# A change to a kernel

A Trainium2 kernel in raw Bass. Each change is traced through the code before it is run; then its result is given, and at the end why.

## The inputs

The reference program's inputs, by name, type and shape:

~~~text
L0_attn_a_x: float32 [32, 256, 128]
L0_attn_a_qn_w: float32 [128]
L0_attn_a_qn_b: float32 [128]
L0_attn_a_q_w: float32 [128, 128]
L0_attn_a_q_b: float32 [128]
L0_attn_a_kvn_w: float32 [128]
L0_attn_a_kvn_b: float32 [128]
L0_attn_a_kv_w: float32 [128, 256]
L0_attn_a_kv_b: float32 [256]
L0_attn_a_out_w: float32 [128, 128]
L0_attn_a_out_b: float32 [128]
L0_attn_a_ln_w: float32 [8]
L0_attn_a_ln_b: float32 [8]
L0_attn_a_rh_w: float32 [128, 1]
L0_attn_a_rh_b: float32 [1]
L0_attn_b_mem: float32 [64, 128]
L0_attn_b_wq: float32 [128, 128]
L0_attn_b_wk: float32 [128, 128]
L0_attn_b_wv: float32 [128, 128]
L0_attn_b_wo: float32 [128, 128]
L0_attn_b_w1: float32 [512, 128]
L0_attn_b_b1: float32 [512]
L0_attn_b_w2: float32 [128, 512]
L0_attn_b_b2: float32 [128]
L0_attn_b_lin1: float32 [128, 128]
L0_attn_b_lin2: float32 [128, 128]
L0_attn_b_alpha: float32 []
L0_attn_b_theta: float32 []
L0_ffn_W_r: float32 [128, 128]
L0_ffn_W_k: float32 [128, 128]
L0_ffn_W_v: float32 [128, 128]
L0_ffn_mu_r: float32 [128]
L0_ffn_mu_k: float32 [128]
~~~

## The kernel

This version passes the check below. Parts that the changes do not touch are left out, as marked.

~~~python
from contextlib import ExitStack
import numpy as np
import concourse.bass as bass
from concourse import mybir
ALU = mybir.AluOpType
ACT = mybir.ActivationFunctionType
AX = mybir.AxisListType
F32 = mybir.dt.float32
BF16 = mybir.dt.bfloat16
F16 = mybir.dt.float16
I32 = mybir.dt.int32
P = 128
T = 256
NT = T // P
# ... lines 15 to 17 left out
EPS = 1e-5
UN = 4
NEWTON = 3
SHIFT_ROW = 6 * HD
PM = 64
W = 64
H2, HD2 = 4, 32
HID = 512
NC = HID // P
KEYS = PM + P
def phase_a(nc, dram, B, held):
    ctx = ExitStack()
    def sb(name, shape, dt=F32):
        return ctx.enter_context(nc.sbuf_tensor("a_" + name, shape, dt))
    def ps(name, shape):
        return ctx.enter_context(nc.psum_tensor("a_" + name, shape, F32))
    ident = sb("ident", [P, P])
    wcat = sb("wcat", [P, 3 * P + 2])
    owp = sb("owp", [P, NG, P])
    wr_t, wk_t, wv_t = sb("wr_t", [P, P]), sb("wk_t", [P, P]), sb("wv_t", [P, P])
# ... lines 38 to 45 left out
    idle = sb("idle", [P, 1])
    fold = sb("fold", [P, 4])
    X = sb("X", [P, UN, NT, P])
    st6, mv = sb("st6", [P, NT, 6]), sb("mv", [P, NT, 2])
# ... lines 50 to 69 left out
    FZ, FZT = sb("FZ", [P, NT, P]), sb("FZT", [P, 1 + T])
    DZ, XR, XK, KR, KA = (sb(n, [P, T]) for n in ("DZ", "XR", "XK", "KR", "KA"))
    TH, GV, X2 = sb("TH", [P, NT, P]), sb("GV", [P, NT, P]), sb("X2", [P, 2, NT, P])
    psS = [ps(f"psS{i}", [P, NT, T]) for i in range(2)]
    psE = [ps(f"psE{i}", [P, 2, T]) for i in range(2)]
    psV, psA, psB, psC = (ps(n, [P, 512]) for n in ("psV", "psA", "psB", "psC"))
# ... lines 76 to 78 left out
    S = {n: semaphore(n) for n in """
        zeros fold_q foldw bias_ps bias fold mhalf qcols kcols ones_v
        stats affine rstd z zT_ps zT rrecip rr proj0_ps proj1_ps y0 y1 v0 v1 rad0 rad1 radsum radclip radsq erad
        cosed sined rot sum8 centred square var8 vareps hrstd normed normedT_ps q1 kh kl qh qr qm ql
        scores_ps max mxT_ps mT mh ml vx xo
        expt_ps exp pv_ps ot srecip on outp_ps x1
        fstats faffine frstd fz fzT_ps fzT dz xr xk kr_ps krelu th kact v_ps gv x2""".split()}
    def ring(name, n):
        return [semaphore(f"{name}{i}") for i in range(n)]
    const_in, init_in = ring("const_in", 1)[0], ring("init_in", 1)[0]
# ... lines 89 to 91 left out
    FIRST = 9
    TURNS = (B - FIRST - 1) // UN
    block = ctx.enter_context(nc.Block())
    def steps(eng, body):
        for c in range(B + FIRST):
            body(0, c)
    def on(c, lag):
        return 0 <= c - lag < B
    def count(name, j, c, lag, per=1, back=0):
        return max(j * (UN * per) + per * (c - lag + 1) - back, 0) if isinstance(j, int) and c - lag < B else \
            per * B if c - lag >= B else j * (UN * per) + per * (c - lag + 1) - back
    def wait(eng, name, j, c, lag, per=1, back=0):
        n = count(name, j, c, lag, per, back)
        if not isinstance(n, int) or n > 0:
            eng.wait_ge(S[name], n)
    def count_dma(sems, j, c, lag, dmas=1):
# ... lines 108 to 111 left out
    def wait_dma(eng, sems, j, c, lag, dmas=1):
        n = count_dma(sems, j, c, lag, dmas)
        if not isinstance(n, int) or n > 0:
            eng.wait_ge(sems[(c - lag) % len(sems)], n)
# ... lines 116 to 127 left out
    def _(sp):
        for dst, src in CONSTS:
            sp.dma_start(dst, src).then_inc(const_in, 16)
        sp.wait_ge(S["zeros"], 6)
        for dst, src in INITS:
# ... lines 133 to 136 left out
        def body(j, c):
# ... lines 138 to 200 left out
    def _(pe):
# ... lines 202 to 222 left out
        def body(j, c):
# ... lines 224 to 304 left out
    def _(act):
        act.wait_ge(S["mhalf"], 1)
        def load(j, c):
            wait(act, "xo", j, c, UN)
            act.dma_start(X[:, c % UN, :, :], dram["x"][bass.ds(j * UN + c, 1), :, :].rearrange("b (t p) d -> p (b t) d", p=P)).then_inc(x_in[c % UN], 16)
# ... lines 310 to 316 left out
        def body(j, c):
            for p in range(NP):
# ... lines 319 to 347 left out
                if p == 4 and on(c, 8):
                    b = c - 8
                    wait(act, "x2", j, c, 8)
                    dst = dram["x2"][bass.ds(j * UN + b, 1), :, :].rearrange("b (t p) d -> p (b t) d", p=P)
# ... lines 352 to 372 left out
    def _(dve):
# ... lines 374 to 390 left out
        nc.vector.tensor_tensor(ebias[:], psA[:, 0:3 * P], ebias[:], ALU.add).then_inc(S["bias"], 1)
# ... lines 392 to 395 left out
        def stats(j, c, lag, names, src, s6, m2):
            for t in range(NT):
                nc.vector.bn_stats(s6[:, t, :], src[:, t, :]).then_inc(S[names], 1)
            wait(dve, names, j, c, lag, per=2 * NT, back=NT)
            nc.vector.memset(idle[:], 0.0)
            for t in range(NT):
                nc.vector.bn_aggr(m2[:, t, :], s6[:, t, :]).then_inc(S[names], 1)
            wait(dve, names, j, c, lag, per=2 * NT)
# ... lines 404 to 417 left out
        def body(j, c):
            for p in range(NP):
# ... lines 420 to 441 left out
                        nc.vector.tensor_scalar(s12[:, 0, :], mv[:, :, 1], EPS, None, ALU.add).then_inc(S["affine"], 1)
                        nc.vector.tensor_scalar(s12[:, 1, :], mv[:, :, 1], 1.0 + EPS, EPS * EPS, ALU.mult, ALU.add).then_inc(S["affine"], 1)
# ... lines 444 to 461 left out
                if p == 2:
                    if on(c, 8):
# ... lines 464 to 469 left out
                        nc.vector.scalar_tensor_tensor(out=X2[:, (c - 8) % 2, :, :], in0=GV[:], scalar=0.5, in1=X1[:, (c - 8) % 2, :, :],
                                                       op0=ALU.mult, op1=ALU.add).then_inc(S["x2"], 1)
                if p == 3:
                    if on(c, 7):
# ... lines 474 to 480 left out
                        nc.vector.tensor_scalar(fs[:], fmv[:, :, 1], EPS, None, ALU.add).then_inc(S["faffine"], 1)
                    if on(c, 1):
                        wait(dve, "kh", j, c, 1)
                        nc.vector.tensor_tensor(KP[:, 1, :], psB[:, T:2 * T], KP[:, 0, :], ALU.subtract).then_inc(S["kl"], 1)
                    if on(c, 7):
                        wait(dve, "frstd", j, c, 7)
                        wait(dve, "fzT_ps", j, c, 8)
                        for t in range(NT):
                            z = nc.vector.tensor_scalar(FZ[:, t, :], x1[:, t, :], fmv[:, t, 0:1], fs[:, t:t + 1], ALU.subtract, ALU.mult)
                        z.then_inc(S["fz"], 1)
                if p == 5 and on(c, 0):
# ... lines 492 to 502 left out
                    wait(dve, "erad", j, c, 0, per=2, back=1)
                    nc.vector.tensor_scalar(erad[:], erad[:], EPS, None, ALU.mult).then_inc(S["erad"], 1)
# ... lines 505 to 507 left out
                if p == 7:
                    if on(c, 7):
                        for name, dst, col in (("xr", XR, 4), ("xk", XK, 5)):
                            wait(dve, "dz", j, c, 7)
                            wait(dve, "kr_ps", j, c, 8)
                            nc.vector.scalar_tensor_tensor(out=dst[:], in0=DZ[:], scalar=vecs[:, col:col + 1], in1=FZT[:, 0:T],
                                                           op0=ALU.mult, op1=ALU.add).then_inc(S[name], 1)
                if p == 7 and on(c, 0):
                    wait(dve, "rot", j, c, 0)
                    nc.vector.reduce_sum(sm[:], YS[:].rearrange("p t (g e) -> p (t g) e", e=HD), AX.X).then_inc(S["sum8"], 1)
# ... lines 518 to 523 left out
    def _(pool):
        pool.wait_ge(const_in, 16 * len(CONSTS))
        pool.wait_ge(S["mhalf"], 1)
        pool.wait_ge(S["ones_v"], 1)
        pool.wait_ge(S["bias"], 1)
        pool.wait_ge(init_in, 16 * len(INITS))
        def body(j, c):
            if on(c, 0):
                wait(pool, "affine", j, c, 0, per=2)
                s = s12[:].rearrange("p a t -> p (a t)")
                nc.gpsimd.tensor_tensor(s, s, mhalf[:, 0:2 * NT], ALU.pow).then_inc(S["rstd"], 1)
# ... lines 535 to 538 left out
                nc.gpsimd.tensor_tensor(ON[:], OT[:, (c - 7) % 2, :, :], RS[:], ALU.mult).then_inc(S["on"], 1)
# ... lines 540 to 547 left out
            if on(c, 4):
# ... lines 549 to 552 left out
                nc.gpsimd.tensor_tensor(MP[:, 1, :], MT[:], MP[:, 0, :], ALU.subtract).then_inc(S["ml"], 1)
# ... lines 554 to 564 left out
            if on(c, 1):
# ... lines 566 to 568 left out
                nc.gpsimd.tensor_tensor(Q2[:], Q1[:], QP[:, 0, :], ALU.subtract).then_inc(S["qr"], 1)
# ... lines 570 to 572 left out
                nc.gpsimd.tensor_tensor(QP[:, 2, :], Q2[:], QP[:, 1, :], ALU.subtract).then_inc(S["ql"], 1)
# ... lines 574 to 579 left out
            if on(c, 7):
                wait(pool, "fzT", j, c, 7)
                nc.gpsimd.tensor_tensor(DZ[:], FZT[:, 1:1 + T], FZT[:, 0:T], ALU.subtract).then_inc(S["dz"], 1)
# ... lines 583 to 592 left out
            if on(c, 7):
                wait(pool, "krelu", j, c, 7)
                wait(pool, "v_ps", j, c, 8)
                nc.gpsimd.tensor_tensor(KA[:], KR[:], KR[:], ALU.mult).then_inc(S["kact"], 1)
        steps(pool, body)
    return ctx
def phase_b(nc, dram, B, held):
# ... lines 600 to 603 left out
    def sb(name, shape, dt=F32):
        return ctx.enter_context(nc.sbuf_tensor("b_" + name, shape, dt))
    def ps(name, shape):
        return ctx.enter_context(nc.psum_tensor("b_" + name, shape, F32))
    ident, identb = sb("ident", [P, P]), sb("identb", [P, P], BF16)
    wq_t, wk_t, wv_t, wo_t = (sb(n, [P, P]) for n in ("wq_t", "wk_t", "wv_t", "wo_t"))
# ... lines 610 to 622 left out
    idle = sb("idle", [P, 1])
    X = sb("X", [P, 3, NT, P])
    st6, mv, rs = sb("st6", [P, NT, 6]), sb("mv", [P, NT, 2]), sb("rs", [P, NT])
# ... lines 626 to 633 left out
    SW, SWB = sb("SW", [P, 2, T]), sb("SWB", [P, 2, P])
    TH, HH = sb("TH", [P, HID]), sb("HH", [P, 2, HID])
    HT = sb("HT", [P, NC, P])
    ET, ER = sb("ET", [P, 2, P]), sb("ER", [P, 2, P])
    E1 = sb("E1", [P, TILES])
    U, DZ = sb("U", [P, HID]), sb("DZ", [P, 2, HID])
# ... lines 640 to 642 left out
    g1, g2, psZ, psD, psR, psM, psP = (ps(n, [P, 512]) for n in ("g1", "g2", "psZ", "psD", "psR", "psM", "psP"))
# ... lines 644 to 649 left out
    S = {n: semaphore(n) for n in """
        zeros b1a b1b b1c b1d b1e b1f b1g wts pmcols_x pmcols_k
        stats affine rstd z zT_ps zT qk_ps q k v_ps v
        logits_ps max negmax exp recip norm pt_ps pt pv_ps ot wo_ps sw swb
        z1_ps th h2 hT_ps hT pred_ps et etw er_ps er dh_ps u w dz dw2_ps dw1_ps
        db1 upd""".split()}
    def ring(name, n):
        return [semaphore(f"{name}{i}") for i in range(n)]
    const_in, zt_out, sw_out, x_in = ring("const_in", 1)[0], ring("zt_out", UN), ring("sw_out", 2), ring("x_in", 3)
    fin_out = ring("fin_out", 1)[0]
    block = ctx.enter_context(nc.Block())
    def steps(slot):
        for s in range(-4, TILES + 1):
            slot(s)
# ... lines 664 to 667 left out
    def wait_t(eng, name, i):
        if i >= 0:
            eng.wait_ge(S[name], max(min(i, TILES - 1), 1))
    def wait_s(eng, name, b, first=0):
        if b >= first:
            eng.wait_ge(S[name], min(b, N - 1) - first + 1)
    def wait_dma(eng, sems, b):
        n = len(sems)
        if b >= 1:
            eng.wait_ge(sems[b % n], 16 * ((b - (b % n or n)) // n + 1))
# ... lines 678 to 683 left out
    def _(sp):
        sp.wait_ge(S["zeros"], 3)
        for dst, src in CONSTS:
            sp.dma_start(dst, src).then_inc(const_in, 16)
        def load(b):
            wait_s(sp, "z", b - 3)
            sp.dma_start(X[:, b % 3, :, :], dram["x2"][b - 1:b, :, :].rearrange("b (t p) d -> p (b t) d", p=P)).then_inc(x_in[b % 3], 16)
        def slot(s):
            if s % 2 == 0 and 1 <= (s + 8) // 2 < N:
                load((s + 8) // 2)
            if s % 2 == 1:
                b = (s + 3) // 2
                if 1 <= b < N:
                    wait_s(sp, "zT", b)
                    sp.dma_start(dram["zT"][b - 1:b, :, :].rearrange("b p t -> p (b t)"), XT[:, b % UN, PM:PM + T]).then_inc(zt_out[b % UN], 16)
                b = (s - 1) // 2
                if 1 <= b < N:
                    wait_t(sp, "sw", 2 * b + 1)
                    sp.dma_start(dram["swT"][b - 1:b, :, :].rearrange("b p t -> p (b t)"), SW[:, b % 2, :]).then_inc(sw_out[b % 2], 16)
# ... lines 703 to 708 left out
        for i in range(UN):
            sp.wait_ge(zt_out[i], 16 * (B // UN))
        for i in range(2):
            sp.wait_ge(sw_out[i], 16 * (B // 2))
        sp.wait_ge(fin_out, 64)
    @block.tensor
    def _(pe):
        pe.wait_ge(const_in, 16 * len(CONSTS))
# ... lines 717 to 723 left out
        def z1(i):
            b, t = i // 2, i % 2
            wait_s(pe, "zT", b)
# ... lines 727 to 729 left out
        def er(i):
            wait_t(pe, "sw", i + 1)
            nc.tensor.transpose(psER, ET[:, i % 2, :], ident[:]).then_inc(S["er_ps"], 1)
        def scores(i):
# ... lines 734 to 740 left out
            for pair in range(2):
                for blk in range(2):
                    at = PM * (2 * t + blk)
# ... lines 744 to 746 left out
        def dw1(i):
            b, t = i // 2, i % 2
            wait_t(pe, "dz", i)
            nc.tensor.matmul(g1[:], Z[:, b % UN, t, :], DZ[:, t, :], start=(i == 0), stop=(i == TILES - 1), skip_group_check=True).then_inc(S["dw1_ps"], 1)
# ... lines 751 to 774 left out
        def zT(b):
            wait_s(pe, "z", b)
            wait_s(pe, "v", b - 1)
            for t in range(NT):
                mm = nc.tensor.transpose(psM[:, t * P:(t + 1) * P], Z[:, b % UN, t, :], ident[:])
            mm.then_inc(S["zT_ps"], 1)
        def pv(i):
# ... lines 782 to 784 left out
            wait_t(pe, "dz", i - 2)
# ... lines 786 to 790 left out
        def qk(b):
            wait_s(pe, "zT", b)
            nc.tensor.matmul(psM[:, 0:T], wq_t[:], XT[:, b % UN, PM:PM + T], start=True, stop=True)
            nc.tensor.matmul(psM[:, T:2 * T], wk_t[:], XT[:, b % UN, PM:PM + T], start=True, stop=True).then_inc(S["qk_ps"], 1)
        def v(b):
# ... lines 796 to 799 left out
            for n in range(4):
                mm = nc.tensor.matmul(psM[:, n * P:(n + 1) * P], XT[:, b % UN, PM * n:PM * n + P], wv_t[:], start=True, stop=True)
            mm.then_inc(S["v_ps"], 1)
# ... lines 803 to 806 left out
        def slot(s):
# ... lines 808 to 825 left out
            if s % 2 == 1 and seg((s + 3) // 2):
                zT((s + 3) // 2)
# ... lines 828 to 835 left out
        steps(slot)
        wait_t(pe, "db1", TILES - 1)
        nc.tensor.transpose(psM[:, 0:P], DBR[:], ident[:]).then_inc(S["upd"], 1)
        pe.wait_ge(S["upd"], 3)
        for n in range(NC):
            mm = nc.tensor.transpose(psR[:, n * P:(n + 1) * P], W2N[:, n * P:(n + 1) * P], ident[:])
        mm.then_inc(S["upd"], 1)
    @block.scalar
    def _(act):
        act.wait_ge(const_in, 16 * len(CONSTS))
        act.wait_ge(S["wts"], 1)
        def sw(i):
# ... lines 848 to 851 left out
            nc.scalar.activation(SW[:, b % 2, t * P:(t + 1) * P], psER, ACT.Copy).then_inc(S["sw"], 1)
        def qk(b):
            wait_s(act, "qk_ps", b)
            wait_t(act, "logits_ps", 2 * b - 3)
            for h in range(H2):
                rows = slice(HD2 * h, HD2 * h + HD2)
                q = nc.scalar.activation(QT[rows, b % 2, h // 2, :, PM * (h % 2):PM * (h % 2) + PM], psM[rows, 0:T].rearrange("p (i q) -> p i q", i=4),
                                         ACT.Copy, scale=float(HD2) ** -0.5)
# ... lines 860 to 862 left out
            nc.scalar.activation(KT[:, b % 2, PM:PM + T], psM[:, T:2 * T], ACT.Copy).then_inc(S["k"], 1)
        def tanh(i):
            wait_t(act, "z1_ps", i)
            wait_t(act, "w", i - 1)
            nc.scalar.activation(TH[:], psZ[:], ACT.Tanh, scale=0.5).then_inc(S["th"], 1)
        def er(i):
            wait_t(act, "er_ps", i)
            wait_t(act, "dw2_ps", i - 2)
            nc.scalar.activation(ER[:, i % 2, :], psER, ACT.Copy).then_inc(S["er"], 1)
        def hT(i):
            wait_t(act, "hT_ps", i)
            wait_t(act, "pred_ps", i - 1)
            nc.scalar.activation(HT[:].rearrange("p c t -> p (c t)"), psR[:], ACT.Copy).then_inc(S["hT"], 1)
        def exps(i, half):
            wait_t(act, "negmax", i)
            wait_t(act, "pt_ps", i - 2)
            for n in (2 * half, 2 * half + 1):
                e = nc.scalar.activation(PR[:, i % 2, n, :], psL[:, n, :], ACT.Exp, bias=mx[:, i % 2, n:n + 1], accum_out=sm[:, i % 2, n:n + 1])
            if half == 1:
                e.then_inc(S["exp"], 1)
        def pt(i):
            wait_t(act, "pt_ps", i)
            wait_t(act, "pv_ps", i - 1)
            nc.scalar.activation(PT[:].rearrange("p n q -> p (n q)"), psR[:], ACT.Copy).then_inc(S["pt"], 1)
        def zT(b):
# ... lines 888 to 892 left out
            nc.scalar.activation(XT[:, b % UN, PM:PM + T], psM[:, 0:T], ACT.Copy).then_inc(S["zT"], 1)
        def ot(i):
            wait_t(act, "pv_ps", i)
            wait_t(act, "wo_ps", i - 1)
            nc.scalar.activation(OT[:], psPV, ACT.Copy).then_inc(S["ot"], 1)
        def slot(s):
# ... lines 899 to 912 left out
            if s % 2 == 1 and seg((s + 3) // 2):
                zT((s + 3) // 2)
# ... lines 915 to 918 left out
        steps(slot)
    @block.vector
    def _(dve):
# ... lines 922 to 929 left out
        nc.vector.memset(wpm[:, 0:PM], float(B))
        nc.vector.memset(E1[:], 0.0)
        nc.vector.memset(DBR[:], 0.0)
        dve.wait_ge(const_in, 16 * len(CONSTS))
        nc.vector.tensor_copy(b1s[0][:], b1r[:]).then_inc(S["b1a"], 1)
        dve.wait_ge(S["b1a"], 1)
        nc.vector.tensor_tensor(b1rest[:], b1r[:], b1s[0][:], ALU.subtract).then_inc(S["b1b"], 1)
# ... lines 937 to 939 left out
        nc.vector.tensor_tensor(b1s[2][:], b1rest[:], b1s[1][:], ALU.subtract).then_inc(S["b1e"], 1)
        nc.vector.tensor_scalar(b1p[:], b1s[0][:], ident[0:3, 0:1], None, ALU.mult).then_inc(S["b1f"], 1)
        dve.wait_ge(S["b1f"], 1)
        nc.vector.scalar_tensor_tensor(out=b1p[:], in0=b1s[1][:], scalar=ident[0:3, 1:2], in1=b1p[:], op0=ALU.mult, op1=ALU.add).then_inc(S["b1g"], 1)
        dve.wait_ge(S["b1g"], 1)
        dve.wait_ge(S["b1e"], 1)
        nc.vector.scalar_tensor_tensor(out=b1p[:], in0=b1s[2][:], scalar=ident[0:3, 2:3], in1=b1p[:], op0=ALU.mult, op1=ALU.add)
# ... lines 947 to 949 left out
        def v(b):
            wait_s(dve, "v_ps", b)
            wait_t(dve, "pv_ps", 2 * b - 3)
            nc.vector.tensor_copy(V[:, b % 2, :, :].rearrange("p t d -> p (t d)"), psM[:]).then_inc(S["v"], 1)
        def dz(i):
# ... lines 955 to 958 left out
            nc.vector.scalar_tensor_tensor(out=DZ[:, i % 2, :], in0=U[:], scalar=1.0, in1=psD[:], op0=ALU.add, op1=ALU.mult).then_inc(S["dz"], 1)
# ... lines 960 to 968 left out
        def h2(i):
            wait_t(dve, "th", i)
            wait_t(dve, "dw2_ps", i - 2)
            wait_t(dve, "hT_ps", i - 2)
            nc.vector.scalar_tensor_tensor(out=HH[:, i % 2, :], in0=TH[:], scalar=1.0, in1=psZ[:], op0=ALU.add, op1=ALU.mult).then_inc(S["h2"], 1)
        def row_max(i):
            wait_t(dve, "logits_ps", i)
            wait_t(dve, "exp", i - 2)
            nc.vector.reduce_max(mx[:, i % 2, :], psL[:], AX.X).then_inc(S["max"], 1)
            wait_t(dve, "max", i)
            nc.vector.tensor_scalar(mx[:, i % 2, :], mx[:, i % 2, :], -1.0, None, ALU.mult).then_inc(S["negmax"], 1)
        def uw(i):
            wait_t(dve, "h2", i)
            wait_t(dve, "dz", i - 1)
            nc.vector.scalar_tensor_tensor(out=U[:], in0=TH[:], scalar=-1.0, in1=HH[:, i % 2, :], op0=ALU.add, op1=ALU.mult).then_inc(S["u"], 1)
            wait_t(dve, "u", i)
            nc.vector.scalar_tensor_tensor(out=U[:], in0=U[:], scalar=-0.5, in1=TH[:], op0=ALU.mult, op1=ALU.add).then_inc(S["w"], 1)
        def stats(b):
            wait_dma(dve, x_in, b)
            for t in range(NT):
                nc.vector.bn_stats(st6[:, t, :], X[:, b % 3, t, :]).then_inc(S["stats"], 1)
            dve.wait_ge(S["stats"], 4 * (b - 1) + 2)
            nc.vector.memset(idle[:], 0.0)
            for t in range(NT):
                nc.vector.bn_aggr(mv[:, t, :], st6[:, t, :]).then_inc(S["stats"], 1)
            dve.wait_ge(S["stats"], 4 * b)
            nc.vector.tensor_scalar(rs[:], mv[:, :, 1], EPS, None, ALU.add).then_inc(S["affine"], 1)
        def z(b):
# ... lines 997 to 999 left out
            wait_s(dve, "rstd", b, first=1)
            wait_t(dve, "dw1_ps", 2 * (b - UN) + 1)
            for t in range(NT):
                last = nc.vector.tensor_scalar(Z[:, b % UN, t, :], X[:, b % 3, t, :], mv[:, t, 0:1], rs[:, t:t + 1], ALU.subtract, ALU.mult)
            last.then_inc(S["z"], 1)
        def et(i):
# ... lines 1006 to 1012 left out
            if i == 0:
# ... lines 1014 to 1016 left out
                nc.vector.reduce_sum(E1[:, 0:1], e, AX.X).then_inc(S["etw"], 1)
        def slot(s):
            if s % 2 == 1 and seg((s + 1) // 2):
                v((s + 1) // 2)
            if tile(s - 1):
                dz(s - 1)
# ... lines 1023 to 1032 left out
            if s % 2 == 1 and 1 <= (s + 5) // 2 < N:
                stats((s + 5) // 2)
# ... lines 1035 to 1038 left out
        steps(slot)
# ... lines 1040 to 1042 left out
        nc.vector.reduce_sum(db2[:], E1[:], AX.X).then_inc(S["b1d"], 1)
# ... lines 1044 to 1053 left out
        nc.vector.scalar_tensor_tensor(out=B1N[:], in0=psM[:, 0:P].rearrange("p (n r) -> p n r", r=32)[:, :, 0], scalar=step_w[:], in1=B1N[:], op0=ALU.mult, op1=ALU.add)
# ... lines 1055 to 1057 left out
    def _(pool):
        pool.wait_ge(const_in, 16 * len(CONSTS))
        pool.wait_ge(S["wts"], 1)
        def slot(s):
            if s == -2:
                pool.wait_ge(S["zT"], 1)
# ... lines 1064 to 1067 left out
            if s == -1:
                pool.wait_ge(S["v_ps"], 1)
                nc.gpsimd.tensor_copy(XT[:, 0, 0:PM], XT[:, 0, PM:2 * PM]).then_inc(S["pmcols_x"], 1)
                pool.wait_ge(S["logits_ps"], 1)
                nc.gpsimd.tensor_copy(KT[:, 0, 0:PM], KT[:, 0, PM:2 * PM]).then_inc(S["pmcols_k"], 1)
            if tile(s):
                b, t = s // 2, s % 2
                wait_t(pool, "sw", s)
                wait_t(pool, "et", s - 2)
                nc.gpsimd.tensor_tensor(SWB[:, s % 2, :], b2col[:].broadcast_to([P, P]), SW[:, b % 2, t * P:(t + 1) * P], ALU.subtract).then_inc(S["swb"], 1)
            if s % 2 == 1 and 1 <= (s + 5) // 2 < N:
                b = (s + 5) // 2
                wait_s(pool, "affine", b, first=1)
                nc.gpsimd.tensor_tensor(rs[:], rs[:], mhalf[:], ALU.pow).then_inc(S["rstd"], 1)
        steps(slot)
    return ctx
def phase_d(nc, dram, B, held):
    ctx = ExitStack()
    def sb(name, shape, dt=F32):
        return ctx.enter_context(nc.sbuf_tensor("d_" + name, shape, dt))
    def ps(name, shape):
        return ctx.enter_context(nc.psum_tensor("d_" + name, shape, F32))
    ident = sb("ident", [P, P])
    w1n, w2tn, b1n, b2n = sb("w1n", [P, HID]), sb("w2tn", [P, NC, P]), sb("b1n", [P, NC]), sb("b2n", [P, 1])
    b1h = sb("b1h", [P, NC])
    l1_t, l2_t = sb("l1_t", [P, P]), sb("l2_t", [P, P])
    wr_t, wk_t, wv_t = sb("wr_t", [P, P]), sb("wk_t", [P, P]), sb("wv_t", [P, P])
# ... lines 1095 to 1106 stand in the diff
    TH, GV, X4 = sb("TH", [P, NT, P]), sb("GV", [P, NT, P]), sb("X4", [P, 2, NT, P])
    psH = [ps(f"psH{i}", [P, 2, T]) for i in range(2)]
    psO, psG, psM, psF, psK, psV = (ps(n, [P, 512]) for n in ("psO", "psG", "psM", "psF", "psK", "psV"))
    def semaphore(name):
# ... lines 1111 to 1321 stand in the diff
    mel_max = 2595.0 * np.log10(1.0 + 4000.0 / 200.0)
    mel = np.linspace(0.0, mel_max, half, dtype=np.float32)
    scale = np.power(np.float32(10.0), mel / np.float32(2595.0)) - np.float32(1.0)
    fb = np.float32(200.0) * scale / np.float32(1000.0)
    angle = np.arange(tokens, dtype=np.float32)[:, None] * fb[None, :]
    cos, sin = np.cos(angle), np.sin(angle)
    cos = np.tile(np.repeat(cos, 2, axis=1), (1, 2 * H))
    sin = np.tile(np.stack([-sin, sin], axis=-1).reshape(tokens, HD), (1, 2 * H))
    return [np.ascontiguousarray(a.reshape(NT, P, 2 * P).transpose(1, 0, 2), dtype=np.float32) for a in (cos, sin)]
def window_masks():
    q, k = np.arange(P)[:, None] % PM, np.arange(P)[None, :]
    x = np.where((k > q) & (k <= q + W), 0.0, -1e30)
    memory = np.where((k >= PM) & (k - PM <= q), 0.0, -1e30)
    return np.stack([np.tile(x, (1, 4)), np.tile(memory, (1, 4))], axis=1).astype(mybir.dt.np(BF16))
def build(nc, dram, B):
    for phase in (phase_a, phase_b, phase_d):
        held = []
        with phase(nc, dram, B, held):
            pass
        nc.clear_and_free_semaphores(held)
        nc.all_engine_barrier()
def kernel(**inputs):
    import concourse.bacc as bacc
    from concourse.bass_utils import run_bass_kernel_spmd
    a = {k[len("L0_attn_a_"):]: np.asarray(v) for k, v in inputs.items() if k.startswith("L0_attn_a_")}
    m = {k[len("L0_attn_b_"):]: np.asarray(v) for k, v in inputs.items() if k.startswith("L0_attn_b_")}
    f = {k[len("L0_ffn_"):]: np.asarray(v) for k, v in inputs.items() if k.startswith("L0_ffn_")}
    B = a["x"].shape[0]
    cos, sin = rotary_tables(T)
    by_row = lambda v: np.tile(np.repeat(v, NP), 2)
    arrays = {
# ... lines 1353 to 1355 left out
        "W_rT": f["W_r"].T, "W_kT": f["W_k"].T, "W_vT": f["W_v"].T, "mu": np.stack([f["mu_r"], f["mu_k"]], axis=1),
        "ident": np.eye(P, dtype=np.float32), "identb": np.eye(P).astype(mybir.dt.np(BF16)), "cos": cos, "sin": sin,
        "ones16": np.ones((2, NP * T), np.float16), "zeros16": np.zeros((HD, NP * T), mybir.dt.np(BF16)), "maskb": window_masks(),
        "mem": m["mem"], "wq_t": m["wq"].T, "wk_t": m["wk"].T, "wv_t": m["wv"].T, "wo_t": m["wo"].T,
        "w1_t": m["w1"].T, "w2": m["w2"], "w2_t": m["w2"].T, "b1": m["b1"], "b1col": m["b1"].reshape(NC, P).T, "b2": m["b2"],
# ... lines 1361 to 1364 left out
    dram = {k[:-3]: nc.dram_tensor(k, v.shape, mybir.dt.from_np(v.dtype), kind="ExternalInput").ap() for k, v in arrays.items()}
    scratch = {
        "kparts": ([2, 2, 2, P // 2, T], F16), "qparts": ([2, 2, 3, P // 2, T], BF16), "maxrows": ([2, 2, 2, 2 * NP, P], BF16),
        "sums": ([2, 4, NG * T], F32), "recips": ([2, 4, NG * T], F32), "x2": ([B, T, P], F32), "zT": ([B, P, T], F32), "swT": ([B, P, T], F32),
        "w1n": ([P, HID], F32), "w2tn": ([P, HID], F32), "b1n": ([P, NC], F32), "b2n": ([P, 1], F32),
    }
    for name, (shape, dt) in scratch.items():
        dram[name] = nc.dram_tensor(name, shape, dt, kind="Internal").ap()
    dram["out"] = nc.dram_tensor("out", [B, T, P], F32, kind="ExternalOutput").ap()
    build(nc, dram, B)
    return run_bass_kernel_spmd(nc, [arrays], core_ids=[0]).results[0]["out"]
~~~

## The check

Each version is built for the chip and then run in the instruction-level simulator with its race detector on. The run must end, and the outputs must be finite and agree with the reference within bounds. A version can fail by a data race, a semaphore race, a deadlock, NaN or inf, wrong values, a read of memory that it has not written, or a refusal by the build. The simulator fills memory that was never written with NaN and refuses most reads of bytes that still belong to an earlier tile.

## Change 1, to the kernel above

~~~diff
--- before.py
+++ after.py
@@ -1095,12 +1095,12 @@
     mu = sb("mu", [P, 2])
     mhalf = sb("mhalf", [P, NT])
     idle = sb("idle", [P, 1])
-    ZT, SW, X = sb("ZT", [P, 2, T]), sb("SW", [P, 2, T]), sb("X", [P, 2, NT, P])
+    ZT, SW, X = sb("ZT", [P, 3, T]), sb("SW", [P, 3, T]), sb("X", [P, 3, NT, P])
     HT = sb("HT", [P, 2, NC, T])
     OM = sb("OM", [P, T])
     TG = sb("TG", [P, 2, T])
     MA, MB = sb("MA", [P, T]), sb("MB", [P, T])
-    X3 = sb("X3", [P, 2, NT, P])
+    X3 = sb("X3", [P, 3, NT, P])
     st6, mv, rs = sb("st6", [P, NT, 6]), sb("mv", [P, NT, 2]), sb("rs", [P, NT])
     FZ, FZT = sb("FZ", [P, NT, P]), sb("FZT", [P, 1 + T])
     DZ, XR, XK, KR, KA = (sb(n, [P, T]) for n in ("DZ", "XR", "XK", "KR", "KA"))
@@ -1111,211 +1111,243 @@
         held.append(nc.alloc_semaphore(name="d_" + name))
         return held[-1]
     S = {n: semaphore(n) for n in """
-        init h_ps h om_ps om g1_ps g2_ps tg1 tg2 ma mb mc m_ps x3 stats affine rstd fz fzT_ps fzT dz xr xk kr_ps krelu th kact v_ps gv x4""".split()}
+        init h_ps h om_ps om g_ps tg ma mb mc m_ps x3 stats affine rstd fz fzT_ps fzT dz xr xk kr_ps krelu th kact v_ps gv x4""".split()}
     def ring(name, n):
         return [semaphore(f"{name}{i}") for i in range(n)]
-    const_in, in_z, in_s, in_x, out_x = ring("const_in", 1)[0], ring("in_z", 2), ring("in_s", 2), ring("in_x", 2), ring("out_x", 2)
-    FIRST = 3
-    TURNS = (B - UN) // UN
+    const_in, in_z, in_s, in_x, out_x = ring("const_in", 1)[0], ring("in_z", 3), ring("in_s", 3), ring("in_x", 3), ring("out_x", 2)
     block = ctx.enter_context(nc.Block())
-    def steps(eng, body):
-        for c in range(B + FIRST):
-            body(0, c)
-    def on(c, lag):
-        return 0 <= c - lag < B
-    def wait(eng, name, j, c, lag, per=1, back=0):
-        n = per * (c - lag + 1) - back if c - lag < B else per * B
-        if n > 0:
-            eng.wait_ge(S[name], j * (UN * per) + n)
-    def wait_dma(eng, sems, j, c, lag):
-        b, n = c - lag, len(sems)
-        while b >= B:
-            b -= n
+    def steps(body):
+        for c in range(B + 5):
+            body(c)
+    def on(b):
+        return 0 <= b < B
+    def wait(eng, name, b, per=1, back=0):
         if b >= 0:
-            eng.wait_ge(sems[b % n], j * (UN // n * 16) + 16 * (b // n + 1))
+            eng.wait_ge(S[name], per * (min(b, B - 1) + 1) - (back if b < B else 0))
+    def wait_dma(eng, sems, b):
+        if b >= 0:
+            eng.wait_ge(sems[b % len(sems)], 16 * (b // len(sems) + 1))
     CONSTS = [(ident[:], dram["ident"]), (w1n[:], dram["w1n"]), (w2tn[:].rearrange("p c d -> p (c d)"), dram["w2tn"]), (b1n[:], dram["b1n"]), (b2n[:], dram["b2n"]),
               (l1_t[:], dram["lin1_t"]), (l2_t[:], dram["lin2_t"]), (wr_t[:], dram["W_rT"]), (wk_t[:], dram["W_kT"]), (wv_t[:], dram["W_vT"]), (mu[:], dram["mu"])]
     @block.sync
     def _(sp):
         for dst, src in CONSTS:
             sp.dma_start(dst, src).then_inc(const_in, 16)
+        def load_z(b):
+            wait(sp, "h_ps", b - 3, per=NC)
+            sp.dma_start(ZT[:, b % 3, :], dram["zT"][b:b + 1, :, :].rearrange("b p t -> p (b t)")).then_inc(in_z[b % 3], 16)
+        def load_s(b):
+            wait(sp, "g_ps", b - 3)
+            wait(sp, "ma", b - 3)
+            sp.dma_start(SW[:, b % 3, :], dram["swT"][b:b + 1, :, :].rearrange("b p t -> p (b t)")).then_inc(in_s[b % 3], 16)
+        def load_x(b):
+            wait(sp, "x3", b - 3)
+            sp.dma_start(X[:, b % 3, :, :], dram["x2"][b:b + 1, :, :].rearrange("b (t p) d -> p (b t) d", p=P)).then_inc(in_x[b % 3], 16)
+        def store(b):
+            wait(sp, "x4", b)
+            sp.dma_start(dram["out"][b:b + 1, :, :].rearrange("b (t p) d -> p (b t) d", p=P), X4[:, b % 2, :, :]).then_inc(out_x[b % 2], 16)
+        for b in range(2):
+            load_z(b)
+        load_s(0)
+        load_x(0)
+        def body(c):
+            if on(c + 1):
+                load_s(c + 1)
+            if on(c + 1):
+                load_x(c + 1)
+            if on(c - 4):
+                store(c - 4)
+            if on(c + 2):
+                load_z(c + 2)
+        steps(body)
         for i in range(2):
             sp.wait_ge(out_x[i], 16 * (B // 2))
     @block.tensor
     def _(pe):
         pe.wait_ge(const_in, 16 * len(CONSTS))
-        def hidden(j, c, n):
+        def hidden(b, n):
             if n == 0:
-                wait_dma(pe, in_z, j, c, 0)
+                wait_dma(pe, in_z, b)
             if n % 2 == 0:
-                wait(pe, "h", j, c, 1, per=NC, back=NC - 2 - n)
-            nc.tensor.matmul(psH[n // 2][:, n % 2, :], w1n[:, n * P:(n + 1) * P], ZT[:, c % 2, :], start=True, stop=True).then_inc(S["h_ps"], 1)
-        def body(j, c):
-            if on(c, 1):
-                wait(pe, "h", j, c, 1, per=NC)
-                wait(pe, "om", j, c, 2)
+                wait(pe, "h", b - 1, per=NC, back=2 - n)
+            nc.tensor.matmul(psH[n // 2][:, n % 2, :], w1n[:, n * P:(n + 1) * P], ZT[:, b % 3, :], start=True, stop=True).then_inc(S["h_ps"], 1)
+        def out_mem(b):
+            wait(pe, "om", b - 1)
+            for n in range(NC):
+                wait(pe, "h", b, per=NC, back=NC - 1 - n)
+                mm = nc.tensor.matmul(psO[:, 0:T], w2tn[:, n, :], HT[:, b % 2, n, :], start=(n == 0), stop=(n == NC - 1))
+            mm.then_inc(S["om_ps"], 1)
+        def ffn_kr(b):
+            wait(pe, "xk", b)
+            wait(pe, "xr", b)
+            wait(pe, "krelu", b - 1)
+            wait(pe, "th", b - 1)
+            nc.tensor.matmul(psK[:, 0:T], wk_t[:], XK[:], start=True, stop=True)
+            for t in range(NT):
+                mm = nc.tensor.matmul(psK[:, T + t * P:T + (t + 1) * P], XR[:, t * P:(t + 1) * P], wr_t[:], start=True, stop=True)
+            mm.then_inc(S["kr_ps"], 1)
+        def gates(b):
+            wait_dma(pe, in_s, b)
+            wait(pe, "tg", b - 1)
+            nc.tensor.matmul(psG[:, 0:T], l1_t[:], SW[:, b % 3, :], start=True, stop=True)
+            wait(pe, "om", b)
+            nc.tensor.matmul(psG[:, T:2 * T], l2_t[:], OM[:], start=True, stop=True).then_inc(S["g_ps"], 1)
+        def fzT(b):
+            wait(pe, "fz", b)
+            wait(pe, "fzT", b - 1)
+            for t in range(NT):
+                mm = nc.tensor.transpose(psF[:, t * P:(t + 1) * P], FZ[:, t, :], ident[:])
+            mm.then_inc(S["fzT_ps"], 1)
+        def ffn_v(b):
+            wait(pe, "kact", b)
+            wait(pe, "gv", b - 1)
+            for t in range(NT):
+                mm = nc.tensor.matmul(psV[:, t * P:(t + 1) * P], KA[:, t * P:(t + 1) * P], wv_t[:], start=True, stop=True)
+            mm.then_inc(S["v_ps"], 1)
+        def merge(b):
+            wait(pe, "mc", b)
+            wait(pe, "x3", b - 1)
+            for t in range(NT):
+                mm = nc.tensor.transpose(psM[:, t * P:(t + 1) * P], MA[:, t * P:(t + 1) * P], ident[:])
+            mm.then_inc(S["m_ps"], 1)
+        def body(c):
+            if on(c - 1):
+                out_mem(c - 1)
+            if on(c - 3):
+                ffn_kr(c - 3)
+            if on(c - 1):
+                gates(c - 1)
+            if on(c - 2):
+                fzT(c - 2)
+            if on(c):
                 for n in range(NC):
-                    mm = nc.tensor.matmul(psO[:, 0:T], w2tn[:, n, :], HT[:, (c - 1) % 2, n, :], start=(n == 0), stop=(n == NC - 1))
-                mm.then_inc(S["om_ps"], 1)
-            if on(c, 2):
-                wait(pe, "fz", j, c, 2)
-                wait(pe, "fzT", j, c, 3)
-                for t in range(NT):
-                    mm = nc.tensor.transpose(psF[:, t * P:(t + 1) * P], FZ[:, t, :], ident[:])
-                mm.then_inc(S["fzT_ps"], 1)
-            if on(c, 1):
-                wait_dma(pe, in_s, j, c, 1)
-                wait(pe, "tg2", j, c, 2)
-                nc.tensor.matmul(psG[:, 0:T], l1_t[:], SW[:, (c - 1) % 2, :], start=True, stop=True).then_inc(S["g1_ps"], 1)
-            if on(c, 0):
-                hidden(j, c, 0)
-                hidden(j, c, 1)
-            if on(c, 1):
-                wait(pe, "om", j, c, 1)
-                nc.tensor.matmul(psG[:, T:2 * T], l2_t[:], OM[:], start=True, stop=True).then_inc(S["g2_ps"], 1)
-            if on(c, 2):
-                wait(pe, "xk", j, c, 2)
-                wait(pe, "xr", j, c, 2)
-                wait(pe, "th", j, c, 3)
-                nc.tensor.matmul(psK[:, 0:T], wk_t[:], XK[:], start=True, stop=True)
-                for t in range(NT):
-                    mm = nc.tensor.matmul(psK[:, T + t * P:T + (t + 1) * P], XR[:, t * P:(t + 1) * P], wr_t[:], start=True, stop=True)
-                mm.then_inc(S["kr_ps"], 1)
-            if on(c, 0):
-                hidden(j, c, 2)
-                hidden(j, c, 3)
-            if on(c, 1):
-                wait(pe, "mc", j, c, 1)
-                wait(pe, "x3", j, c, 2)
-                for t in range(NT):
-                    mm = nc.tensor.transpose(psM[:, t * P:(t + 1) * P], MA[:, t * P:(t + 1) * P], ident[:])
-                mm.then_inc(S["m_ps"], 1)
-            if on(c, 2):
-                wait(pe, "kact", j, c, 2)
-                wait(pe, "gv", j, c, 3)
-                for t in range(NT):
-                    mm = nc.tensor.matmul(psV[:, t * P:(t + 1) * P], KA[:, t * P:(t + 1) * P], wv_t[:], start=True, stop=True)
-                mm.then_inc(S["v_ps"], 1)
-        steps(pe, body)
+                    hidden(c, n)
+            if on(c - 3):
+                ffn_v(c - 3)
+            if on(c - 1):
+                merge(c - 1)
+        steps(body)
     @block.scalar
     def _(act):
         act.wait_ge(const_in, 16 * len(CONSTS))
         act.wait_ge(S["init"], 1)
         nc.scalar.preload_act_table_set("silu_and_others")
-        def load(j, c):
-            at = bass.ds(j * UN + c, 1)
-            wait(act, "h_ps", j, c, 2, per=NC)
-            act.dma_start(ZT[:, c % 2, :], dram["zT"][at, :, :].rearrange("b p t -> p (b t)")).then_inc(in_z[c % 2], 16)
-        def load_h(j, c):
-            at = bass.ds(j * UN + (c - 1), 1)
-            b = c - 1
-            wait(act, "ma", j, c, 3)
-            wait(act, "g1_ps", j, c, 3)
-            act.dma_start(SW[:, b % 2, :], dram["swT"][at, :, :].rearrange("b p t -> p (b t)")).then_inc(in_s[b % 2], 16)
-            wait(act, "x3", j, c, 3)
-            act.dma_start(X[:, b % 2, :, :], dram["x2"][at, :, :].rearrange("b (t p) d -> p (b t) d", p=P)).then_inc(in_x[b % 2], 16)
-        load(0, 0)
-        def body(j, c):
-            if on(c + 1, 0):
-                load(j, c + 1)
-            if on(c + 1, 1):
-                load_h(j, c + 1)
-            if on(c, 3):
-                b = c - 3
-                wait(act, "x4", j, c, 3)
-                act.dma_start(dram["out"][bass.ds(j * UN + b, 1), :, :].rearrange("b (t p) d -> p (b t) d", p=P), X4[:, b % 2, :, :]).then_inc(out_x[b % 2], 16)
-            if on(c, 1):
-                wait(act, "om_ps", j, c, 1)
-                wait(act, "g2_ps", j, c, 2)
-                wait(act, "mb", j, c, 2)
-                nc.scalar.activation(OM[:], psO[:, 0:T], ACT.Identity, bias=b2n[:, 0:1]).then_inc(S["om"], 1)
-            if on(c, 2):
-                wait(act, "fzT_ps", j, c, 2)
-                wait(act, "xr", j, c, 3)
-                wait(act, "xk", j, c, 3)
-                nc.scalar.activation(FZT[:, 1:1 + T], psF[:, 0:T], ACT.Copy).then_inc(S["fzT"], 1)
-            if on(c, 0):
-                for n in range(2):
-                    wait(act, "h_ps", j, c, 0, per=NC, back=2)
-                    wait(act, "om_ps", j, c, 2)
-                    nc.scalar.activation(HT[:, c % 2, n, :], psH[n // 2][:, n % 2, :], ACT.Silu, bias=b1n[:, n:n + 1]).then_inc(S["h"], 1)
-            if on(c, 1):
-                wait(act, "g1_ps", j, c, 1)
-                wait(act, "g2_ps", j, c, 1)
-                wait(act, "ma", j, c, 2)
-                wait(act, "mb", j, c, 2)
-                nc.scalar.activation(TG[:].rearrange("p g t -> p (g t)"), psG[:], ACT.Tanh, scale=0.5).then_inc(S["tg2"], 1)
-            if on(c, 0):
-                for n in range(2, 4):
-                    wait(act, "h_ps", j, c, 0, per=NC)
-                    nc.scalar.activation(HT[:, c % 2, n, :], psH[n // 2][:, n % 2, :], ACT.Silu, bias=b1n[:, n:n + 1]).then_inc(S["h"], 1)
-            if on(c, 2):
-                wait(act, "kr_ps", j, c, 2)
-                wait(act, "kact", j, c, 3)
-                nc.scalar.activation(KR[:], psK[:, 0:T], ACT.Relu).then_inc(S["krelu"], 1)
-                wait(act, "gv", j, c, 3)
-                nc.scalar.activation(TH[:], psK[:, T:2 * T], ACT.Tanh, scale=0.5).then_inc(S["th"], 1)
-        steps(act, body)
+        def om(b):
+            wait(act, "om_ps", b)
+            wait(act, "g_ps", b - 1)
+            wait(act, "mb", b - 1)
+            nc.scalar.activation(OM[:], psO[:, 0:T], ACT.Identity, bias=b2n[:, 0:1]).then_inc(S["om"], 1)
+        def kr(b):
+            wait(act, "kr_ps", b)
+            wait(act, "kact", b - 1)
+            nc.scalar.activation(KR[:], psK[:, 0:T], ACT.Relu).then_inc(S["krelu"], 1)
+            wait(act, "gv", b - 1)
+            nc.scalar.activation(TH[:], psK[:, T:2 * T], ACT.Tanh, scale=0.5).then_inc(S["th"], 1)
+        def tg(b):
+            wait(act, "g_ps", b)
+            wait(act, "ma", b - 1)
+            wait(act, "mb", b - 1)
+            nc.scalar.activation(TG[:].rearrange("p g t -> p (g t)"), psG[:], ACT.Tanh, scale=0.5).then_inc(S["tg"], 1)
+        def fzT(b):
+            wait(act, "fzT_ps", b)
+            wait(act, "xr", b - 1)
+            wait(act, "xk", b - 1)
+            nc.scalar.activation(FZT[:, 1:1 + T], psF[:, 0:T], ACT.Copy).then_inc(S["fzT"], 1)
+        def silu(b, n):
+            wait(act, "h_ps", b, per=NC, back=2 - 2 * (n // 2))
+            wait(act, "om_ps", b - 2)
+            nc.scalar.activation(HT[:, b % 2, n, :], psH[n // 2][:, n % 2, :], ACT.Silu, bias=b1n[:, n:n + 1]).then_inc(S["h"], 1)
+        def body(c):
+            if on(c - 1):
+                om(c - 1)
+            if on(c - 3):
+                kr(c - 3)
+            if on(c - 1):
+                tg(c - 1)
+            if on(c - 2):
+                fzT(c - 2)
+            if on(c):
+                for n in range(NC):
+                    silu(c, n)
+        steps(body)
     @block.vector
     def _(dve):
         nc.vector.memset(mhalf[:], -0.5)
         nc.vector.memset(FZT[:], 0.0).then_inc(S["init"], 1)
         dve.wait_ge(const_in, 16 * len(CONSTS))
         dve.wait_ge(S["init"], 1)
-        def body(j, c):
-            if on(c, 2):
-                x3 = X3[:, (c - 2) % 2, :, :]
-                for t in range(NT):
-                    nc.vector.bn_stats(st6[:, t, :], x3[:, t, :]).then_inc(S["stats"], 1)
-                wait(dve, "stats", j, c, 2, per=2 * NT, back=NT)
-                nc.vector.memset(idle[:], 0.0)
-                for t in range(NT):
-                    nc.vector.bn_aggr(mv[:, t, :], st6[:, t, :]).then_inc(S["stats"], 1)
-                wait(dve, "stats", j, c, 2, per=2 * NT)
-                nc.vector.tensor_scalar(rs[:], mv[:, :, 1], EPS, None, ALU.add).then_inc(S["affine"], 1)
-                wait(dve, "rstd", j, c, 2)
-                wait(dve, "fzT_ps", j, c, 3)
-                for t in range(NT):
-                    z = nc.vector.tensor_scalar(FZ[:, t, :], x3[:, t, :], mv[:, t, 0:1], rs[:, t:t + 1], ALU.subtract, ALU.mult)
-                z.then_inc(S["fz"], 1)
-                for name, dst, col in (("xr", XR, 0), ("xk", XK, 1)):
-                    wait(dve, "dz", j, c, 2)
-                    wait(dve, "kr_ps", j, c, 3)
-                    nc.vector.scalar_tensor_tensor(out=dst[:], in0=DZ[:], scalar=mu[:, col:col + 1], in1=FZT[:, 0:T],
-                                                   op0=ALU.mult, op1=ALU.add).then_inc(S[name], 1)
-            if on(c, 1):
-                wait(dve, "tg2", j, c, 1)
-                wait(dve, "m_ps", j, c, 2)
-                nc.vector.scalar_tensor_tensor(out=MA[:], in0=TG[:, 0, :], scalar=1.0, in1=SW[:, (c - 1) % 2, :], op0=ALU.add, op1=ALU.mult).then_inc(S["ma"], 1)
-                nc.vector.scalar_tensor_tensor(out=MB[:], in0=TG[:, 1, :], scalar=1.0, in1=OM[:], op0=ALU.add, op1=ALU.mult).then_inc(S["mb"], 1)
-                wait(dve, "mb", j, c, 1)
-                nc.vector.tensor_tensor(MA[:], MA[:], MB[:], ALU.add).then_inc(S["mc"], 1)
-            if on(c, 2):
-                wait(dve, "th", j, c, 2)
-                wait(dve, "v_ps", j, c, 2)
-                nc.vector.scalar_tensor_tensor(out=GV[:], in0=TH[:], scalar=1.0, in1=psV[:, 0:T].rearrange("p (t d) -> p t d", t=NT), op0=ALU.add, op1=ALU.mult).then_inc(S["gv"], 1)
-                wait(dve, "gv", j, c, 2)
-                wait_dma(dve, out_x, j, c, 3)
-                nc.vector.scalar_tensor_tensor(out=X4[:, (c - 2) % 2, :, :], in0=GV[:], scalar=0.5, in1=x3, op0=ALU.mult, op1=ALU.add).then_inc(S["x4"], 1)
-            if on(c, 1):
-                wait(dve, "m_ps", j, c, 1)
-                wait_dma(dve, in_x, j, c, 1)
-                nc.vector.scalar_tensor_tensor(out=X3[:, (c - 1) % 2, :, :], in0=psM[:, 0:T].rearrange("p (t d) -> p t d", t=NT), scalar=0.5, in1=X[:, (c - 1) % 2, :, :], op0=ALU.mult, op1=ALU.add).then_inc(S["x3"], 1)
-                wait(dve, "x3", j, c, 1)
-        steps(dve, body)
+        def x3(b):
+            wait(dve, "m_ps", b)
+            wait_dma(dve, in_x, b)
+            nc.vector.scalar_tensor_tensor(out=X3[:, b % 3, :, :], in0=psM[:, 0:T].rearrange("p (t d) -> p t d", t=NT), scalar=0.5, in1=X[:, b % 3, :, :],
+                                           op0=ALU.mult, op1=ALU.add).then_inc(S["x3"], 1)
+        def stats(b):
+            wait(dve, "x3", b)
+            for t in range(NT):
+                nc.vector.bn_stats(st6[:, t, :], X3[:, b % 3, t, :]).then_inc(S["stats"], 1)
+            wait(dve, "stats", b, per=2 * NT, back=NT)
+            nc.vector.memset(idle[:], 0.0)
+            for t in range(NT):
+                nc.vector.bn_aggr(mv[:, t, :], st6[:, t, :]).then_inc(S["stats"], 1)
+            wait(dve, "stats", b, per=2 * NT)
+            nc.vector.tensor_scalar(rs[:], mv[:, :, 1], EPS, None, ALU.add).then_inc(S["affine"], 1)
+        def gv(b):
+            wait(dve, "th", b)
+            wait(dve, "v_ps", b)
+            wait(dve, "x4", b - 1)
+            nc.vector.scalar_tensor_tensor(out=GV[:], in0=TH[:], scalar=1.0, in1=psV[:, 0:T].rearrange("p (t d) -> p t d", t=NT), op0=ALU.add, op1=ALU.mult).then_inc(S["gv"], 1)
+            wait(dve, "gv", b)
+            wait_dma(dve, out_x, b - 2)
+            nc.vector.scalar_tensor_tensor(out=X4[:, b % 2, :, :], in0=GV[:], scalar=0.5, in1=X3[:, b % 3, :, :], op0=ALU.mult, op1=ALU.add).then_inc(S["x4"], 1)
+        def fz(b):
+            wait(dve, "rstd", b)
+            wait(dve, "fzT_ps", b - 1)
+            for t in range(NT):
+                z = nc.vector.tensor_scalar(FZ[:, t, :], X3[:, b % 3, t, :], mv[:, t, 0:1], rs[:, t:t + 1], ALU.subtract, ALU.mult)
+            z.then_inc(S["fz"], 1)
+        def merge(b):
+            wait(dve, "tg", b)
+            wait(dve, "m_ps", b - 1)
+            nc.vector.scalar_tensor_tensor(out=MA[:], in0=TG[:, 0, :], scalar=1.0, in1=SW[:, b % 3, :], op0=ALU.add, op1=ALU.mult).then_inc(S["ma"], 1)
+            nc.vector.scalar_tensor_tensor(out=MB[:], in0=TG[:, 1, :], scalar=1.0, in1=OM[:], op0=ALU.add, op1=ALU.mult).then_inc(S["mb"], 1)
+            wait(dve, "mb", b)
+            wait(dve, "ma", b)
+            nc.vector.tensor_tensor(MA[:], MA[:], MB[:], ALU.add).then_inc(S["mc"], 1)
+        def shift(b):
+            wait(dve, "dz", b)
+            wait(dve, "kr_ps", b - 1)
+            for name, dst, col in (("xk", XK, 1), ("xr", XR, 0)):
+                nc.vector.scalar_tensor_tensor(out=dst[:], in0=DZ[:], scalar=mu[:, col:col + 1], in1=FZT[:, 0:T],
+                                               op0=ALU.mult, op1=ALU.add).then_inc(S[name], 1)
+        def body(c):
+            if on(c - 2):
+                x3(c - 2)
+                stats(c - 2)
+            if on(c - 4):
+                gv(c - 4)
+            if on(c - 2):
+                fz(c - 2)
+            if on(c - 1):
+                merge(c - 1)
+            if on(c - 2):
+                shift(c - 2)
+        steps(body)
     @block.gpsimd
     def _(pool):
         pool.wait_ge(S["init"], 1)
-        def body(j, c):
-            if on(c, 2):
-                wait(pool, "affine", j, c, 2)
+        def body(c):
+            if on(c - 2):
+                wait(pool, "affine", c - 2)
                 nc.gpsimd.tensor_tensor(rs[:], rs[:], mhalf[:], ALU.pow).then_inc(S["rstd"], 1)
-                wait(pool, "fzT", j, c, 2)
+            if on(c - 3):
+                wait(pool, "krelu", c - 3)
+                wait(pool, "v_ps", c - 4)
+                nc.gpsimd.tensor_tensor(KA[:], KR[:], KR[:], ALU.mult).then_inc(S["kact"], 1)
+            if on(c - 2):
+                wait(pool, "fzT", c - 2)
+                wait(pool, "xr", c - 3)
                 nc.gpsimd.tensor_tensor(DZ[:], FZT[:, 1:1 + T], FZT[:, 0:T], ALU.subtract).then_inc(S["dz"], 1)
-                wait(pool, "krelu", j, c, 2)
-                wait(pool, "v_ps", j, c, 3)
-                nc.gpsimd.tensor_tensor(KA[:], KR[:], KR[:], ALU.mult).then_inc(S["kact"], 1)
-        steps(pool, body)
+        steps(body)
     return ctx
 def rotary_tables(tokens):
     half = HD // 2
~~~

### Trace

1. Hunks, all in `phase_d`.
- Hunk 1: `ZT`, `SW`, `X` and `X3` grow from 2 to 3 slots.
- Hunk 2, head: `g1_ps g2_ps tg1 tg2` become `g_ps tg`; rings `in_z`, `in_s`, `in_x` get 3 semaphores; `steps` runs B+5 trips; `wait` and `wait_dma` take a batch number.
- SP: takes all loads and the store from ACT.
- PE, ACT, DVE, Pool: bodies reordered with new lags, touching `psO psK psG psF psH psV psM`.

2. Schedule at trip c.
- PE: out_mem(c-1), ffn_kr(c-3), gates(c-1), fzT(c-2), hidden(c), ffn_v(c-3), merge(c-1).
- ACT: om(c-1), kr(c-3), tg(c-1), fzT(c-2), silu(c).
- DVE: x3, stats(c-2), gv(c-4), fz(c-2), merge(c-1), shift(c-2).
- Pool: rstd(c-2), kact(c-3), dz(c-2).
- SP: load_s, load_x(c+1), store(c-4), load_z(c+2).

`wait` gives `per*(b+1)-back`. Every call passes b<B. The last trip c=B+4 does nothing, and store(B-1) and gv(B-1) fall at c=B+3.

3. Is there a wait cycle within a trip? One order meets every same-trip wait.
- DVE x3 needs `m_ps`(c-2) from trip c-1, then stats follows. Pool rstd follows.
- PE out_mem needs `h`(c-1) from the previous trip. ACT om follows.
- PE ffn_kr needs `xk`/`xr`(c-3) and `th`(c-4), both from trip c-1.
- DVE gv(c-4) needs `th` and `v_ps`(c-4), also from trip c-1.
- ACT kr needs `gv`(c-4), now done. PE gates, ACT tg, DVE fz, PE fzT and ACT fzT follow in that order.
- Pool kact, Pool dz, DVE merge (`tg`), DVE shift (`dz`), PE hidden, ACT silu, PE ffn_v (`kact`) and PE merge (`mc`, `x3`(c-2)) complete the trip.

No edge points backwards.

4. Does SP block the others?
- In SP trip c, load_s waits `g_ps`/`ma`(c-2) from compute trip c-1, and load_x waits `x3`(c-2) from compute trip c.
- store waits `x4`(c-4) from trip c. load_z waits `h_ps`(c-1).
- hidden(c) needs load_z(c), issued in SP trip c-2 or in the prologue for c=0,1.
- gates(c-1) needs load_s(c-1) from SP trip c-2. x3(c-2) needs load_x from SP trip c-3.
- gv(c-4) waits `out_x` for c-6, stored in SP trip c-2.

The DMAs that compute waits for all come from earlier SP trips or the prologue, so no deadlock follows.

5. DMA counts. `16*(b//3+1)` on `in_z[b%3]`: b=0 waits `in_z0`≥16, b=3 ≥32, b=4 waits `in_z1`≥32.
- Can two DMAs be in flight on one semaphore? The Trainium skill, "DMA: Bandwidth & Descriptors", warns that a later DMA's increments can fill an earlier count.
- load_z(3) waits `h_ps`≥4, which follows PE's wait on load 0. load_s(3) waits `g_ps`(0) and `ma`(0). load_x(3) waits `x3`(0), which follows DVE's `wait_dma(dve, in_x, 0)`.
- store(b) waits `x4`(b), which follows `wait_dma(dve, out_x, b - 2)`.
- Each semaphore of the rings `in_z`, `in_s`, `in_x` and `out_x` therefore carries one DMA at a time. The final `16 * (B // 2)` is unchanged and matches B stores over two slots.

6. `ZT`, `SW`, `X` reuse.
- The readers of `ZT` slot b%3 are hidden(b-3, 0..3), covered by `wait(sp, "h_ps", b - 3, per=NC)`.
- The readers of `SW` are the first `psG` matmul and `MA`. `g_ps` sits on the second matmul. The Trainium skill, "PSUM — Partial Sum Buffer", states that matmuls start and complete in program order, so the first is covered.
- DVE merge reads `SW` without an `in_s` wait. The chain `wait_dma(pe, in_s, b)` → `g_ps` → `tg` → `wait(dve, "tg", b)` orders it.
- `X` is read only by x3.

7. `psH` banks, each `[P,2,256]` fp32 = 2 KiB.
- hidden(b,0) waits `h`≥4b-2, so silu(b-1,0..1) have left `psH[0]`. hidden(b,2) waits `h`≥4b, which frees `psH[1]`. The old `NC-2-n` gave the same values.
- silu(b,0/1) waits `h_ps`≥4b+2, after both matmuls into the bank. silu(b,2/3) waits ≥4b+4.
- For b=0 PE skips the wait and ACT waits 2, 2, 4, 4.
- PE and ACT are never in one bank together.

8. `psO`, `HT`, `OM`.
- out_mem(b) waits `om`(b-1) and, per n, `h`≥4b+1+n, which is exactly silu(b,n). `start=(n == 0)` opens the only group in that bank.
- silu(b) overwrites `HT` slot b%2 after `om_ps`(b-2).
- om(b) overwrites `OM` after both readers, `g_ps`(b-1) and `mb`(b-1).

9. `psG`, `TG`, `MA`, `MB`.
- gates waits `tg`(b-1) before writing either half. tg waits `g_ps`(b), and `ma`/`mb`(b-1) for `TG`.
- `MA` is rewritten after `m_ps`(b-1), which itself follows `mc`(b-1). That also orders the `MB` rewrite after its reader.
- The add waits for both `mb` and `ma`.
- PE merge waits `mc`(b), and `x3`(b-1) for `psM`.

10. `psK`, `KR`, `TH`, `KA`, `psV`, `GV`.
- ffn_kr waits `krelu`(b-1) and `th`(b-1), the two readers of `psK`.
- `KR` is rewritten after `kact`(b-1), `TH` after `gv`(b-1), `KA` after `v_ps`(b-1), and `psV` after `gv`(b-1).
- `GV` is rewritten after `x4`(b-1), and `X4` after store(b-2).

11. Are three slots enough for `X3`?
- x3(b) is written in trip b+2 and last read by x4(b) in trip b+4. x3(b+3) overwrites it in trip b+5, so the values are right in program order.
- Example: x3(0) at c=2, x4(0) at c=4, x3(3) at c=5.
- x3(3) has no `x4`(0) wait before it: `wait(dve, "x4", b - 1)` for b=1 comes later in trip 5. The DVE's queue order alone is not taken as completion.
- After x4(0), trip 4 runs fz(2) and then merge(3), where DVE waits on its own `mb`(3) and `ma`(3), instructions queued behind x4(0). The Trainium skill's PSUM page gives the VectorE queue as strict FIFO. Those self-waits on later instructions stand between the read and the overwrite.
- At the tail, x3(B-1) at c=B+1 overwrites the slot read by x4(B-4) at c=B. merge(B-1) still runs at c=B, so the same waits are present.

12. `st6`, `mv`, `rs`, `FZ`.
- stats(b) waits `x3`(b), then `stats`≥4b+2 and ≥4b+4.
- The rewrite of `mv` and `rs` follows fz(b-1) through `fz`(b-1) → PE fzT(b-1), then PE merge(b) later in the same trip → `m_ps`(b) → x3(b).
- Pool's `rs` write is awaited by fz through `rstd`.
- `FZ` is rewritten after `fzT_ps`(b-1).

13. `psF`, `FZT`, `DZ`, `XR`, `XK`.
- PE fzT waits `fzT`(b-1). ACT fzT waits `xr`/`xk`(b-1), which follow `dz`(b-1), so Pool's read of `FZT` is finished too. Column 0 comes from the `init` memset.
- dz(b) waits `xr`(b-1) and `fzT`(b). `fzT`(b) follows `xk`(b-1), so both readers of `DZ` are done.
- shift waits `kr_ps`(b-1), issued in the same trip before gates.
- The columns stay xr=0 and xk=1.

14. Removed ACT loads: their waits (`h_ps`, `ma`, `g1_ps`, `x3`, `x4`) all reappear on SP. SP's first loads no longer wait on `const_in`, but they write other tensors. The scratch DRAM comes from earlier phases, behind `nc.all_engine_barrier()`. SBUF grows by 4 KiB per partition and semaphores by one net; PSUM is unchanged. GpSimd operands remain in SBUF.

15. No cycle, count mismatch, bank overlap or changed arithmetic was found. The riskiest new access is x3(b) overwriting the `X3` slot that x4(b-3) read. It is closed only by `wait(dve, "mb", b)` and `wait(dve, "ma", b)` in the intervening merge. The version is expected to pass.

Verdict before the run: it passes the check (chance of passing: 80 in 100).

### Result

The version passed the check. It also gave the right result on a Trainium2 chip.

## Why change 1 passed

A near version failed with a data race:

~~~text
RaceCondition: Single-core race (core 0)
WRITE(d_GV) without proper synchronization with prior op READ(d_GV) which is DVE instruction #3709, but this WRITE is only synchronized with DVE instructions through #3708.
Prior Instruction I-27880 : DVE TensorScalarPtr wait:S[d_out_x0]>=240 out=[dt.float32@d_X4_set:[[512, 128], [1, 256]]] in=[dt.float32@d_GV_set:[[256, 128], [1, 256]], 0.5, dt.float32@d_X3_set:[[768, 128], [1, 256]]] op0=AluOpType.mult reverse0=False op1=AluOpType.add reverse1=False apply_transpose=False is_tensor_scalar_addr=False is_scalar_tensor_tensor=True is_tensor_tensor_scan=False negate_second_output=False  update:S[d_x4]++1
[cut]
~~~

From that version to this one:

~~~diff
--- before.py
+++ after.py
@@ -1295,4 +1295,5 @@
             wait(dve, "th", b)
             wait(dve, "v_ps", b)
+            wait(dve, "x4", b - 1)
             nc.vector.scalar_tensor_tensor(out=GV[:], in0=TH[:], scalar=1.0, in1=psV[:, 0:T].rearrange("p (t d) -> p t d", t=NT), op0=ALU.add, op1=ALU.mult).then_inc(S["gv"], 1)
             wait(dve, "gv", b)
~~~

The weakest place was the reuse of the single `GV` buffer at the end of `phase_d`. In `gv(b)` the `X4` instruction reads `GV`, and `gv(b+1)` overwrites it on the same engine. `wait(dve, "x4", b - 1)` orders the two.

The rule comes from the message: a write must be synchronized with the earlier read, and order on the DVE queue alone does not count.

The prior read waits `d_out_x0>=240`. From `16 * (b // len(sems) + 1)` with argument `b - 2`, that gives `b - 2` = 28, so it is `x4(30)`. The write is likely `gv(31)`, the last batch, which implies B = 32.

In middle trips the self-waits in `merge` and `stats` lie between the pair. At c = B+2 they are gone, but `v_ps`(B-2) follows PE's wait on `fz`(B-1), issued after `x4`(B-3), so that pair is still covered. At c = B+3 only `gv` runs on DVE. Its `th` wait leads through `wait(act, "gv", b - 1)` back to the `GV` write just before the read, which fits "through #3708" against #3709.

The original kernel also had no `x4` wait there. It ran the `stats` self-waits under the same `on(c, 2)` as the `GV` write, so they were present for every batch.

The Trainium skill, "VectorE: DVE Perf Modes", measures stale same-engine reads after writes and does not say whether this write after read harms a chip. The near version on a chip: not run.

The trace in hindsight. Step 10 decided it with "`GV` is rewritten after `x4`(b-1)". It did not run the last trip, where that wait is the sole protection.

Step 15 is false in "closed only by `wait(dve, "mb", b)` and `wait(dve, "ma", b)`". `x3(b)` also waits `m_ps`(b), which follows `mc`(b), a DVE instruction issued after `x4`(b-3).

The counts in steps 5, 7, 8 and 14 recount correctly: 4b-2, 4b+2, 4b+1+n, 4 KiB, one net semaphore. Step 5's final store count assumed an even B.

The pass settles step 11's doubt for the race detector: a wait on a later DVE instruction covers the earlier `X3` read.

To carry over. When a rescheduled pipeline gives stages different lags, trace the last trips for each single buffer reused on one engine. Waits from other stages that separated a read from the next write may have dropped out there; where nothing else covers the read, the pair needs its own wait or an explicit drain.
